# A change to a kernel

A Trainium2 kernel in raw Bass. Each change is traced through the code before it is run; then its result is given, and at the end why.

## The inputs

From the reference program:

~~~python
kernel_name = 'mk_perceiver_d1_seqx_r2_0a252a'
~~~

The reference program's inputs, by name, type and shape:

~~~text
x: float32 [1, 512, 1024]
ctx_2048: float32 [1, 8192, 1024]
L0_xattn_Wq: float32 [1024, 1024]
L0_xattn_Wk: float32 [1024, 1024]
L0_xattn_Wv: float32 [1024, 1024]
L0_attn_Wqkv: float32 [3072, 1024]
L0_attn_Wproj: float32 [1024, 1024]
L0_ffn_wq_gate: int32 [2816, 1024]
L0_ffn_s_gate: float32 [2816]
L0_ffn_wq_up: int32 [2816, 1024]
L0_ffn_s_up: float32 [2816]
L0_ffn_wq_down: int32 [1024, 2816]
L0_ffn_s_down: float32 [1024]
~~~

## The kernel

This version passes the check below. Parts that the changes do not touch are left out, as marked.

~~~python
from contextlib import ExitStack
import concourse.bass as bass
from concourse import mybir
F32 = mybir.dt.float32
F16 = mybir.dt.float16
I32 = mybir.dt.int32
ALU = mybir.AluOpType
ACT = mybir.ActivationFunctionType
AX_X = mybir.AxisListType.X
P = 128
ACT_SCALE = 64.0
W_SCALE = 1024.0
HID_SCALE = 16.0
PROD = ACT_SCALE * W_SCALE
RSQRT_MAGIC = 1597463007.0
NEWTON = 3
def build_perceiver(nc, x, ctx_t, wq_t, wkv_t, wqkv_t, wproj_t, wg_t, wu_t, wd_t, s_gate, s_up, s_down, out):
    N, D = x.shape
    CM = ctx_t.shape[3]
    M = ctx_t.shape[0] * CM
    HID = wd_t.shape[0]
    H1, DH1 = 32, D // 32
    H2, DH2 = 16, D // 16
    TT = N // P
    DC = D // P
    MT = CM // P
    NCH = M // CM
    PASSES = 2
    HP = H1 // PASSES
    GP = HP // 4
    UNITS = GP * MT * 2
    STAGES = PASSES * NCH
    HT = HID // P
    KW = HP * DH1
    assert N == 512 and D == 1024 and KW == 512 and M % CM == 0 and HID % P == 0
    with ExitStack() as stack:
        def sb(name, shape, dt):
            return stack.enter_context(nc.sbuf_tensor(name, shape, dt))
        def sem(name):
            return stack.enter_context(nc.semaphore(name))
        KB = 256
        arena = sb("arena", [P, 218 * KB], F32)
        def region(at_kb, kb, dt=F32):
            r = arena[:, int(at_kb * KB):int((at_kb + kb) * KB)]
            return r if dt == F32 else r.bitcast(dt)
        def pair(at_kb, kb, cols):
            v = region(at_kb, kb, F16).rearrange("p (s d c) -> p s d c", s=2, c=cols)
            return v[:, 0], v[:, 1]
        wkv = [pair(32 * p, 32, 2 * KW) for p in range(PASSES)]
        qT = [region(64 + 16 * p, 16, F16).rearrange("p (h n) -> p h n", n=N) for p in range(PASSES)]
        kT = [region(96 + 8 * b, 8, F16).rearrange("p (h m) -> p h m", m=CM) for b in range(2)]
        values = [region(112 + 4 * b, 4).rearrange("p (t c) -> p t c", c=KW) for b in range(2)]
        ctx_f = region(120, 8).rearrange("p (d m) -> p d m", m=CM)
        ctx_hl = [pair(128 + 8 * b, 8, CM) for b in range(2)]
        keys = [region(144 + 2 * t, 2).rearrange("p (h d) -> p h d", d=DH1) for t in range(MT)]
        keys_sq = region(148, 2).rearrange("p (h d) -> p h d", d=DH1)
        key_stack = [region(150 + 4 * t, 4, F16).rearrange("p (h s d) -> p h s d", s=4, d=DH1) for t in range(MT)]
        probs = [region(158 + 4 * b, 4) for b in range(2)]
        prob_sum = region(166, 32)
        att = region(198, 16).rearrange("p (g n) -> p g n", n=N)
        x_a = region(166, 16).rearrange("p (t c) -> p t c", c=D)
        xa_hl = pair(182, 16, N)
        norm_a = [region(198 + 4 * b, 4) for b in range(2)]
        q_raw = [region(206 + 4 * b, 4).rearrange("p (h d) -> p h d", d=DH1) for b in range(2)]
        q_sq = region(150, 4).rearrange("p (h d) -> p h d", d=DH1)
        q_stack = [region(96 + 8 * b, 8, F16).rearrange("p (h s d) -> p h s d", s=4, d=DH1) for b in range(2)]
        wq = pair(32, 32, D)
        x1 = region(64, 16).rearrange("p (t c) -> p t c", c=D)
        wqkv = [pair(at_, 32, D) for at_ in (0, 32, 166)]
        wproj = pair(0, 32, D)
# ... lines 71 to 80 left out
        w_stage = [region(112 + 4 * b, 4) for b in range(4)]
        ring = [[pair(166 + 8 * r + 4 * m, 4, P) for m in range(2)] for r in range(4)]
        w_down = [pair(4 * j if j < 16 else 140 + 4 * (j - 16), 4, D) for j in range(HT)]
        hid_at = [96 + 2 * j for j in range(8)] + [128 + 2 * j for j in range(6)] + [198 + 2 * j for j in range(8)]
        hid = [pair(a, 2, N) for a in hid_at]
        s_down_b = region(214, 4)
        silu_b = [region(164, 2), sb("silu1", [P, N], F32)[:, :]]
        sg = sb("sg", [P, HT], F32)
        su = sb("su", [P, HT], F32)
        slots = [region(a, 4) for a in (214, 158, 162, 120, 124)]
        ident = sb("ident", [P, P], F32)
        ident16 = sb("ident16", [P, P], F16)
        ones = sb("ones", [P, DH1], F32)
        bn = sb("bn", [P, 2, 6], F32)
        mv = sb("mv", [P, TT, 2], F32)
        nt_v = sb("nt_v", [P, 32], F32)
# ... lines 97 to 102 left out
        ps = stack.enter_context(nc.psum_tensor("ps", [P, 8, 512], F32))
        SCORES, OUTS, WORK = 0, 4, 6
# ... lines 105 to 111 left out
        w_split = sem("w_split")
        dve_step = sem("dve_step")
        normed = sem("normed")
        front_ready = sem("front_ready")
# ... lines 116 to 118 left out
        work_out = sem("work_out")
# ... lines 120 to 122 left out
        key_sq_ready = sem("key_sq_ready")
        key_rs_ready = sem("key_rs_ready")
# ... lines 125 to 128 left out
        probs_ready = sem("probs_ready")
        probs_summed = sem("probs_summed")
        pv_done = sem("pv_done")
        outs_added = sem("outs_added")
# ... lines 133 to 165 left out
                q_order += [("q", t, h) for h in range(2)]
            if t >= 1:
                q_order += [("qt", t - 1, b) for b in range(H1 // 8)]
        for n, task in enumerate(q_order):
            work_no[task] = n
        W0 = len(q_order)
        TASKS = [("K", 0, 0), ("K", 1, 0), ("V", 0, 0), ("T", 0, 0), ("T", 0, 1), ("T", 1, 0), ("T", 1, 1), ("V", 1, 0)]
        NT = len(TASKS)
        def chunk_items():
            out_ = []
            for n, (kind, _, _) in enumerate(TASKS):
                count, cost = (8, 0.25) if kind == "T" else (3 * DC, 1.0)
                out_ += [(n, i, cost, i == count - 1) for i in range(count)]
            return out_
        items = chunk_items()
        total = sum(i[2] for i in items)
        per_step, done, at = [[] for _ in range(UNITS)], 0.0, 0
        for it in items:
            while done >= total / UNITS * (at + 1) - 1e-9 and at < UNITS - 1:
                at += 1
            per_step[at].append(it)
            done += it[2]
        task_end = {it[0]: u for u, its in enumerate(per_step) for it in its if it[3]}
        FRONT_LN1 = 0
        FRONT_DEN = FRONT_LN1 + 2 * TT
        FRONT_BACK = FRONT_DEN + PASSES * GP
        FRONT_LN2 = FRONT_BACK + 2 * TT
        FRONT_LN3 = FRONT_LN2 + 2 * TT
        w_jobs = []
# ... lines 195 to 199 left out
                               len(w_jobs) % 3))
        W_Q, W_KV, W_KV2, W_END = 0, DC, 2 * DC, 3 * DC
        W_SA = W_END
        for part in range(3):
            for d in range(DC):
                w_jobs.append((wqkv_t[d * P:(d + 1) * P, part * D:(part + 1) * D], wqkv[part][0][:, d],
                               wqkv[part][1][:, d], 0 if part == 0 else (0, 3, 4)[len(w_jobs) % 3]))
        W_PROJ = len(w_jobs)
        for d in range(DC):
            w_jobs.append((wproj_t[d * P:(d + 1) * P, :], wproj[0][:, d], wproj[1][:, d], (0, 3, 4)[len(w_jobs) % 3]))
        slot_use = []
        for j, job in enumerate(w_jobs):
            slot_use.append(sum(1 for k in w_jobs[:j] if k[3] == job[3]))
        slot_before = [max([k for k in range(j) if w_jobs[k][3] == w_jobs[j][3]], default=None) for j in range(len(w_jobs))]
        def unit(u):
            g, rest = divmod(u, 2 * MT)
            t, pr = divmod(rest, 2)
            return g, t, 4 * g + 2 * pr
        ctx_v = ctx_t.rearrange("c p d m -> c p (d m)")
        x_v = x.rearrange("(t p) c -> t p c", p=P)
        def at_least(eng, s, n):
            if not isinstance(n, int) or n > 0:
                eng.wait_ge(s, n)
        def stages(eng, emit):
            for p in range(PASSES):
                base = p * NCH
                emit(base, 0, p)
                emit(base + 1, 1, p)
                with eng.Fori(0, (NCH - 4) // 2) as i:
                    for b in range(2):
                        emit(i * 2 + (base + 2 + b), b, p)
                emit(base + NCH - 2, 0, p)
                emit(base + NCH - 1, 1, p)
        def last_of_pass(s):
            return isinstance(s, int) and s % NCH == NCH - 1
        def first_of_pass(s):
            return isinstance(s, int) and s % NCH == 0
        def pass_of_next(s, p):
            return p + 1 if last_of_pass(s) else p
        W_STEPS = (4, 7, 10, 13)
        W1 = W0 + NT * STAGES
        SA_UNITS = H2 * TT
        SA_LAG = 3
# ... lines 243 to 248 left out
        F_AHEAD = 8
        CODE_SCALE = 2.0 ** -14
        GU_SCALE = 1.0 / (CODE_SCALE * ACT_SCALE)
        def f_dest(job):
            m, j = job
            if m == "down":
                return [v.rearrange("p a c -> p (a c)") for v in w_down[j]]
            return [v.rearrange("p a c -> p (a c)") for v in ring[j % 4][m == "up"]]
        def f_turn(j):
            return [f_no[job] for job in [("down", j), ("gate", j + 4), ("up", j + 4)] if job in f_no]
        def after_sp(sp, load_w):
            sp.wait_ge(ctx_split, STAGES)
            for j in range(W_SA + DC, len(w_jobs)):
                load_w(j)
            sp.dma_start(sg[:, :], s_gate).then_inc(scales_loaded, 16)
            sp.dma_start(su[:, :], s_up).then_inc(scales_loaded, 16)
            sp.wait_ge(w_split, len(w_jobs))
            sp.dma_start(s_down_b, s_down.to_broadcast([P, D])).then_inc(scales_loaded, 16)
            for n, (m, j) in enumerate(f_jobs):
                src = {"gate": lambda: wg_t[j].rearrange("p d c -> p (d c)"),
                       "up": lambda: wu_t[j].rearrange("p d c -> p (d c)"),
                       "down": lambda: wd_t[j * P:(j + 1) * P, :]}[m]()
                at_least(sp, f_split, n - 3)
                sp.dma_start(w_stage[n % 4].bitcast(I32), src).then_inc(f_loaded[n % 4], 16)
            for t in range(TT):
                for h in range(2):
                    sp.wait_ge(down_out, 2 * t + h + 1)
                    sp.dma_start(out[t * P:(t + 1) * P, 512 * h:512 * h + 512], x1[:, t, 512 * h:512 * h + 512])\
                        .then_inc(stored, 16)
            sp.wait_ge(stored, 16 * 2 * TT)
        def after_pool(pool):
            pool.wait_ge(att_ready, PASSES * GP)
            nc.gpsimd.memset(mask, 0.0).then_inc(mask_ready, 1)
            pool.wait_ge(mask_ready, 1)
            diagonal = mask[:, 3 * P:4 * P]
            nc.gpsimd.affine_select(out=diagonal, in_=diagonal, compare_op=ALU.is_ge, fill=-1e30, base=0,
                                    pattern=[[-1, P]], channel_multiplier=1).then_inc(mask_ready, 1)
            for j in range(HT):
                pool.wait_ge(hid_hi, j + 1)
                nc.gpsimd.tensor_tensor(hid[j][1][:, 0], silu_b[j % 2], hid[j][0][:, 0], ALU.subtract).then_inc(hid_split, 1)
        def after_act(act, split_w, ln_hi):
            for k in range(2 * TT):
                ln_hi(k // 2, k % 2, FRONT_LN2 + k, 1, xb_hl[0])
            for n in range(3 * DC):
                part, c = divmod(n, DC)
                act.wait_ge(work_ready, W1 + n + 1)
                dst = (q2T[:, c], k2T[:, c], v2[:, c // 2, 512 * (c % 2):512 * (c % 2) + 512])[part]
                nc.scalar.activation(dst, ps[:, WORK + n % 2, :], ACT.Copy, scale=1.0 / PROD).then_inc(work_out, 1)
                split_w(W_SA + DC + n)
            for k in range(SA_UNITS + 9):
                if k < SA_UNITS:
                    L = (k % TT + 1) * P
                    act.wait_ge(sa_masked, k + 1)
                    at_least(act, sa_turned, k - 3)
                    nc.scalar.activation(sa_p[k % 4][:, 0:L], ps[:, k % 4, 0:L], ACT.Exp, bias=sa_neg[:, k:k + 1],
                                         scale=DH2 ** -0.5, accum_out=sa_sum[:, k:k + 1]).then_inc(sa_exp, 1)
                m = k - SA_LAG
                if 0 <= m < SA_UNITS:
                    h, t = divmod(m, TT)
                    act.wait_ge(sa_turned, m + 1)
                    at_least(act, sa_pv, h - 1)
                    nc.scalar.activation(sa_pT[h % 2][:, 0:t + 1, t * P:(t + 1) * P],
                                         ps[:, WORK + m % 2, 0:(t + 1) * P].rearrange("p (k n) -> p k n", n=P),
                                         ACT.Copy).then_inc(sa_turned_out, 1)
                if k >= 16 and k % 8 == 0 or k == SA_UNITS + 8:
                    i = k // 8 - 2
                    act.wait_ge(sa_pv, 2 * i + 2)
                    nc.scalar.activation(sa_out[0][:, i], ps[:, OUTS + i % 2, :], ACT.Copy,
                                         scale=ACT_SCALE).then_inc(sa_out_hi, 1)
            def f_high(n):
                act.wait_ge(f_value, n + 1)
                nc.scalar.activation(f_dest(f_jobs[n])[0], w_stage[n % 4], ACT.Copy).then_inc(f_hi, 1)
# ... lines 321 to 338 left out
        def after_dve(dve, step, split_w, layernorm):
# ... lines 340 to 349 left out
            for k in range(SA_UNITS + 9):
                if k < SA_UNITS:
                    L = (k % TT + 1) * P
# ... lines 353 to 358 left out
                if 1 <= k <= SA_UNITS:
                    m = k - 1
                    L = (m % TT + 1) * P
# ... lines 362 to 370 left out
            def f_float(n):
                dve.wait_ge(f_loaded[n % 4], 16 * (n // 4 + 1))
                nc.vector.tensor_scalar(w_stage[n % 4], w_stage[n % 4].bitcast(I32), -128.0, CODE_SCALE, ALU.add,
                                        ALU.mult).then_inc(f_value, 1)
            def f_low(n):
                hi, lo = f_dest(f_jobs[n])
                dve.wait_ge(f_hi, n + 1)
                nc.vector.tensor_tensor(lo, w_stage[n % 4], hi, ALU.subtract).then_inc(f_split, 1)
# ... lines 379 to 412 left out
        def after_pe(pe, transpose_tokens, split_product):
# ... lines 414 to 489 left out
            pe.wait_ge(hid_split, HT)
            pe.wait_ge(f_split, len(f_jobs))
            for k in range(2 * TT):
                t, h = divmod(k, 2)
# ... lines 494 to 501 left out
        def _(sp):
            for t in range(TT):
                sp.dma_start(x_a[:, t], x_v[t]).then_inc(x_loaded[t], 16)
            def load_w(j):
                src, _, _, slot = w_jobs[j]
                if slot_before[j] is not None:
                    sp.wait_ge(w_split, slot_before[j] + 1)
                sp.dma_start(slots[slot], src).then_inc(w_loaded[slot], 16)
            def load_ctx(c, chunk):
                at_least(sp, ctx_split, c)
                sp.dma_start(region(120, 8), ctx_v[bass.ds(chunk, 1)].rearrange("c p x -> (c p) x"))\
                    .then_inc(ctx_loaded, 16)
# ... lines 514 to 519 left out
            load_ctx(2, 2)
            with sp.Fori(0, NCH - 3) as i:
                load_ctx(i + 3, i + 3)
            for k in range(3):
                load_ctx(NCH + k, k)
            sp.wait_ge(scores_ready, NCH * UNITS)
            sp.dma_start(x1, x.rearrange("(t p) c -> p t c", p=P)).then_inc(x_again, 16)
            load_w(W_END)
            load_ctx(NCH + 3, 3)
            for j in range(W_END + 1, W_SA + DC):
                load_w(j)
            with sp.Fori(0, NCH - 4) as i:
                load_ctx(i + (NCH + 4), i + 4)
            after_sp(sp, load_w)
        @block.gpsimd
        def _(pool):
            nc.gpsimd.memset(ident[:, :], 0.0).then_inc(ident_ready, 1)
            nc.gpsimd.memset(ident16[:, :], 0.0).then_inc(ident_ready, 1)
            nc.gpsimd.memset(ones[:, :], 1.0).then_inc(ident_ready, 1)
            pool.wait_ge(ident_ready, 3)
            for m in (ident, ident16):
                nc.gpsimd.affine_select(out=m[:, :], in_=m[:, :], compare_op=ALU.not_equal, fill=1.0, base=0,
                                        pattern=[[-1, P]], channel_multiplier=1).then_inc(ident_ready, 1)
            def key_tile(c, t):
                n = c * MT + t
                pool.wait_ge(work_out, c * NT + (W0 + t + 1))
                at_least(pool, key_rs_ready, n)
                nc.gpsimd.tensor_tensor(keys_sq, keys[t], keys[t], ALU.mult).then_inc(key_sq_ready, 1)
                pool.wait_ge(key_rs_ready, n + 1)
                nc.gpsimd.tensor_tensor(keys[t], keys[t], rs_key[t][:, :].unsqueeze(2).to_broadcast([P, HP, DH1]),
                                        ALU.mult).then_inc(key_normed, 1)
                pool.wait_ge(key_hi, n + 1)
                nc.gpsimd.tensor_tensor(key_stack[t][:, :, 1::2, :],
                                        keys[t].unsqueeze(2).to_broadcast([P, HP, 2, DH1]),
                                        key_stack[t][:, :, 0::2, :], ALU.subtract).then_inc(key_stacked, 1)
            def stage(s, b, p):
                if isinstance(s, int) and s + 1 >= STAGES:
                    return
                for t in range(MT):
                    key_tile(s + 1, t)
# ... lines 560 to 564 left out
        def _(act):
            def split_w(j):
                src, hi, _, slot = w_jobs[j]
                act.wait_ge(w_loaded[slot], 16 * (slot_use[j] + 1))
                nc.scalar.activation(hi, slots[slot], ACT.Copy, scale=W_SCALE).then_inc(w_hi_ready, 1)
            def ln_hi(t, q, front, ln, hi):
                act.wait_ge(front_ready, front + 1)
                nc.scalar.activation(hi[:, 4 * q:4 * q + 4, t * P:(t + 1) * P],
                                     ps[:, front % 4, :].rearrange("p (d n) -> p d n", n=P), ACT.Copy,
                                     scale=ACT_SCALE).then_inc(ln_hi_ready, 1)
            def ctx_hi(c, b):
                act.wait_ge(ctx_loaded, (c + 1) * 16)
                nc.scalar.activation(ctx_hl[b][0], ctx_f, ACT.Copy, scale=ACT_SCALE).then_inc(ctx_hi_ready, 1)
            def copy_out(c, n, b):
                kind, t, h = TASKS[n]
                no = c * NT + (W0 + n)
                bank = WORK + (W0 + n) % 2
                act.wait_ge(work_ready, no + 1)
                if kind == "K":
                    at_least(act, key_stacked, c * MT + (t - 1))
                    nc.scalar.activation(keys[t], ps[:, bank, :].rearrange("p (h d) -> p h d", d=DH1), ACT.Copy,
                                         scale=1.0 / PROD).then_inc(work_out, 1)
                elif kind == "V":
                    nc.scalar.activation(values[b][:, t], ps[:, bank, :], ACT.Copy,
                                         scale=1.0 / PROD).then_inc(work_out, 1)
                else:
                    nc.scalar.activation(kT[b][:, 8 * h:8 * h + 8, t * P:(t + 1) * P],
                                         ps[:, bank, :].bitcast(F16).rearrange("p (h m) -> p h m", m=P),
                                         ACT.Copy).then_inc(work_out, 1)
            def key_high(c, t):
                act.wait_ge(key_normed, c * MT + (t + 1))
                nc.scalar.activation(key_stack[t][:, :, 0::2, :], keys[t].unsqueeze(2).to_broadcast([P, HP, 2, DH1]),
                                     ACT.Copy).then_inc(key_hi, 1)
# ... lines 598 to 602 left out
            for task in q_order:
                kind, t, h = task
                no = work_no[task]
                act.wait_ge(work_ready, no + 1)
                bank = ps[:, WORK + no % 2, :]
                if kind == "q":
                    if t >= 2 and h == 0:
                        act.wait_ge(q_stacked, t - 1)
                    nc.scalar.activation(q_raw[t % 2][:, 16 * h:16 * h + 16], bank.rearrange("p (h d) -> p h d", d=DH1),
                                         ACT.Copy, scale=1.0 / PROD).then_inc(work_out, 1)
                    split_w(W_KV + 2 * t + h)
                    if h == 1:
                        if t == 0:
                            ctx_hi(0, 0)
                        if t == 2:
                            ctx_hi(1, 1)
                        act.wait_ge(q_normed, t + 1)
                        nc.scalar.activation(q_stack[t % 2][:, :, 0:2, :],
                                             q_raw[t % 2].unsqueeze(2).to_broadcast([P, H1, 2, DH1]),
                                             ACT.Copy).then_inc(q_hi, 1)
                else:
                    dst = qT[8 * h // HP][:, 8 * h % HP:8 * h % HP + 8, t * P:(t + 1) * P]
                    nc.scalar.activation(dst, bank.bitcast(F16).rearrange("p (h m) -> p h m", m=P),
                                         ACT.Copy).then_inc(work_out, 1)
            for n in range(NT):
                copy_out(0, n, 0)
# ... lines 629 to 631 left out
            def stage(s, b, p):
                project = not (isinstance(s, int) and s + 1 >= STAGES)
                for u in range(UNITS):
                    n = s * UNITS + u
                    if isinstance(s, int) and s == 0 and u == 0:
                        act.wait_ge(w_split, W_END)
                    act.wait_ge(scores_ready, n + 1)
                    at_least(act, pv_done, n - 1)
                    at_least(act, probs_summed, n - 1)
                    nc.scalar.activation(probs[u % 2], ps[:, SCORES + 2 * (u % 2):SCORES + 2 * (u % 2) + 2, :]
                                         .rearrange("p a n -> p (a n)"), ACT.Exp,
                                         scale=DH1 ** -0.5 / ACT_SCALE ** 2).then_inc(probs_ready, 1)
                    if isinstance(s, int) and s in (NCH, NCH + 1) and u in W_STEPS:
                        split_w(W_SA + (s - NCH) * 4 + W_STEPS.index(u))
                    if not project:
                        continue
                    if u == 1 and not (isinstance(s, int) and s + 2 >= STAGES):
                        ctx_hi(s + 2, b)
                    for k in range(NT):
                        if task_end[k] == u:
                            copy_out(s + 1, k, 1 - b)
                    for t in range(MT):
                        if task_end[t] + 3 == u:
                            key_high(s + 1, t)
# ... lines 656 to 658 left out
        def _(dve):
            step_no = [0]
            def step(ins):
                ins.then_inc(dve_step, 1)
                step_no[0] = step_no[0] + 1
                dve.wait_ge(dve_step, step_no[0])
            def rsqrt(v, cols, res):
                y, t = nt_y[:, 0:cols], nt_t[:, 0:cols]
                step(nc.vector.tensor_scalar(y.bitcast(I32), v.bitcast(I32), -0.5, RSQRT_MAGIC, ALU.mult, ALU.add))
                for k in range(NEWTON):
                    step(nc.vector.tensor_tensor(t, y, y, ALU.mult))
                    step(nc.vector.scalar_tensor_tensor(t, t, -0.5, v, ALU.mult, ALU.mult))
                    last = nc.vector.scalar_tensor_tensor(res if k == NEWTON - 1 else y, t, 1.5, y, ALU.add, ALU.mult)
                    if k < NEWTON - 1:
                        step(last)
                return last
            def split_w(j):
                src, hi, lo, slot = w_jobs[j]
                dve.wait_ge(w_hi_ready, j + 1)
                nc.vector.scalar_tensor_tensor(lo, slots[slot], W_SCALE, hi, ALU.mult, ALU.subtract).then_inc(w_split, 1)
            def ctx_lo(c, b):
                dve.wait_ge(ctx_hi_ready, c + 1)
                nc.vector.scalar_tensor_tensor(ctx_hl[b][1], ctx_f, ACT_SCALE, ctx_hl[b][0], ALU.mult,
                                               ALU.subtract).then_inc(ctx_split, 1)
            def ln_tile(t, ln, src, norm, front):
                for k in range(2):
                    step(nc.vector.bn_stats(bn[:, k, :], src[:, t, 512 * k:512 * k + 512]))
                step(nc.vector.bn_aggr(mv[:, t, :], bn[:, :, :]))
                step(nc.vector.tensor_scalar(nt_v[:, 0:1], mv[:, t, 1:2], 1e-5, None, ALU.add))
                step(rsqrt(nt_v[:, 0:1], 1, rs_ln[:, t:t + 1]))
                if t >= 2:
                    dve.wait_ge(front_ready, front + 2 * (t - 1))
                nc.vector.tensor_scalar(norm[t % 2], src[:, t], mv[:, t, 0:1], rs_ln[:, t:t + 1], ALU.subtract,
                                        ALU.mult).then_inc(normed, 1)
            def ln_lo(t, q, front, ln, hl):
                dve.wait_ge(ln_hi_ready, ln * 2 * TT + 2 * t + q + 1)
                at = (slice(None), slice(4 * q, 4 * q + 4), slice(t * P, (t + 1) * P))
                nc.vector.scalar_tensor_tensor(hl[1][at], ps[:, front % 4, :].rearrange("p (d n) -> p d n", n=P),
                                               ACT_SCALE, hl[0][at], ALU.mult, ALU.subtract).then_inc(front_free, 1)
            def layernorm(ln, src, norm, hl, front, tile_ready):
                for t in range(TT + 1):
                    if t < TT:
                        tile_ready(t)
                        ln_tile(t, ln, src, norm, front)
                    if t >= 1:
                        for q in range(2):
                            ln_lo(t - 1, q, front + 2 * (t - 1) + q, ln, hl)
            def key_stats(c, t):
                dve.wait_ge(key_sq_ready, c * MT + (t + 1))
                v = nt_v[:, 0:HP]
                step(nc.vector.reduce_sum(v, keys_sq, axis=AX_X))
                step(nc.vector.tensor_scalar(v, v, 1.0 / (DH1 * ACT_SCALE ** 2), 1e-6 / ACT_SCALE ** 2, ALU.mult, ALU.add))
                rsqrt(v, HP, rs_key[t][:, :]).then_inc(key_rs_ready, 1)
            layernorm(0, x_a, norm_a, xa_hl, FRONT_LN1, lambda t: dve.wait_ge(x_loaded[t], 16))
            for j in range(W_Q, W_KV):
                split_w(j)
            for t in range(TT):
                raw = q_raw[t % 2]
                dve.wait_ge(work_out, work_no["q", t, 1] + 1)
                step(nc.vector.tensor_tensor(q_sq, raw, raw, ALU.mult))
                step(nc.vector.reduce_sum(nt_v[:, :], q_sq, axis=AX_X))
# ... lines 720 to 722 left out
                nc.vector.tensor_tensor(raw, raw, rs_q[:, :].unsqueeze(2).to_broadcast([P, H1, DH1]),
                                        ALU.mult).then_inc(q_normed, 1)
                for h in range(2):
                    split_w(W_KV + 2 * t + h)
# ... lines 727 to 734 left out
                if n in (1, 2):
                    key_stats(0, n - 1)
                split_w(W_KV2 + n)
            steps0 = step_no[0]
            STEPS = MT * (3 + 3 * NEWTON - 1)
            def add_outs(count, p, g, bank, first):
                at_least(dve, pv_done, (count + 1) * (2 * MT))
                at_least(dve, outs_added, count)
                if first:
                    ins = nc.vector.tensor_copy(att[:, p * GP + g], ps[:, bank, :])
                else:
                    ins = nc.vector.tensor_tensor(att[:, p * GP + g], ps[:, bank, :], att[:, p * GP + g], ALU.add)
                ins.then_inc(outs_added, 1)
            def stage(s, b, p):
                project = not (isinstance(s, int) and s + 1 >= STAGES)
                step_no[0] = s * STEPS + steps0
                first = first_of_pass(s)
                second = isinstance(s, int) and s % NCH == 1
                for u in range(UNITS):
                    g, t, head = unit(u)
                    n = s * UNITS + u
                    dve.wait_ge(probs_ready, n + 1)
                    at_least(dve, probs_summed, n - 1)
                    acc = prob_sum[:, head * N:(head + 2) * N]
                    if first and t == 0:
                        ins = nc.vector.tensor_copy(acc, probs[u % 2])
                    else:
                        ins = nc.vector.tensor_tensor(acc, acc, probs[u % 2], ALU.add)
                    ins.then_inc(probs_summed, 1)
                    if u % 4 == 1 and not (first and u == 1):
                        g = (u - 2) // 4 % GP
                        add_outs(s * GP + (u - 2) // 4, p, g, OUTS + g % 2, (first and u > 1) or (second and u == 1))
                    if isinstance(s, int) and s in (NCH, NCH + 1) and u in W_STEPS:
                        split_w(W_SA + (s - NCH) * 4 + W_STEPS.index(u))
                    if not project:
                        continue
                    if u == 2 and not (isinstance(s, int) and s + 2 >= STAGES):
                        ctx_lo(s + 2, b)
                    for t in range(MT):
                        if task_end[t] + 1 == u:
                            key_stats(s + 1, t)
                if last_of_pass(s):
                    add_outs(s * GP + GP - 1, p, GP - 1, OUTS + (GP - 1) % 2, False)
                    for g in range(GP):
                        front = FRONT_DEN + p * GP + g
                        dve.wait_ge(front_ready, front + 1)
                        nc.vector.reciprocal(rden, ps[:, front % 4, :]).then_inc(front_free, 1)
                        dve.wait_ge(front_free, front + 1)
                        at_least(dve, outs_added, (s + 1) * GP)
                        nc.vector.tensor_tensor(att[:, p * GP + g], att[:, p * GP + g], rden, ALU.mult)\
                            .then_inc(att_ready, 1)
                        dve.wait_ge(att_ready, p * GP + g + 1)
            stages(dve, stage)
            after_dve(dve, step, split_w, layernorm)
        @block.tensor
        def _(pe):
            def transpose_tokens(front0, norm, ln):
                for t in range(TT):
                    pe.wait_ge(normed, ln * TT + t + 1)
                    for q in range(2):
                        f = front0 + 2 * t + q
                        at_least(pe, front_free, f - 3)
                        for k in range(4):
                            d = 4 * q + k
                            last = nc.tensor.transpose(ps[:, f % 4, k * P:(k + 1) * P], norm[t % 2][:, d * P:(d + 1) * P],
                                                       ident[:, :])
                        last.then_inc(front_ready, 1)
            def split_product(dst, left, right, i, last_item):
                d, k = divmod(i, 3)
                a, b_ = ((0, 0), (0, 1), (1, 0))[k]
                return nc.tensor.matmul(dst, left[a](d), right[b_](d), start=(i == 0), stop=last_item)
            pe.wait_ge(ident_ready, 5)
            transpose_tokens(FRONT_LN1, norm_a, 0)
            pe.wait_ge(w_split, W_KV)
            pe.wait_ge(front_free, FRONT_LN1 + 2 * TT)
            for task in q_order:
# ... lines 811 to 820 left out
                        pe.wait_ge(q_stacked, t + 1)
                    for k in range(8):
                        last = nc.tensor.transpose(ps[:, WORK + no % 2, :].bitcast(F16)[:, k * P:(k + 1) * P],
                                                   q_stack[t % 2][:, 8 * h + k].rearrange("p s d -> p (s d)"), ident16[:, :])
                last.then_inc(work_ready, 1)
            def chunk_item(c, b, p, item):
                n, i, _, ends = item
                kind, t, h = TASKS[n]
                bank = ps[:, WORK + (W0 + n) % 2, :]
                if i == 0:
                    pe.wait_ge(work_out, c * NT + (W0 + n - 1))
                    if n == 0:
                        pe.wait_ge(ctx_split, c + 1)
                    if kind == "T" and h == 0:
                        pe.wait_ge(key_stacked, c * MT + (t + 1))
                if kind == "T":
                    ins = nc.tensor.transpose(bank.bitcast(F16)[:, i * P:(i + 1) * P],
                                              key_stack[t][:, 8 * h + i].rearrange("p s d -> p (s d)"), ident16[:, :])
                else:
                    w0 = 0 if kind == "K" else KW
                    left = [lambda d, v=v: v[:, d, t * P:(t + 1) * P] for v in ctx_hl[b]]
                    right = [lambda d, v=v: v[:, d, w0:w0 + KW] for v in wkv[p]]
                    ins = split_product(bank, left, right, i, ends)
                if ends:
                    ins.then_inc(work_ready, 1)
            def times_values(u, b, p, count):
                g, t, head = unit(u)
                if u % 4 == 0:
                    at_least(pe, outs_added, count - 1)
                for k in range(2):
                    j = (head + k) % 4
                    last = nc.tensor.matmul(ps[32 * j:32 * j + 32, OUTS + g % 2, :],
                                            values[b][:, t, (head + k) * DH1:(head + k + 1) * DH1],
                                            probs[u % 2][:, k * N:(k + 1) * N], start=(t == 0), stop=(t == MT - 1))
                last.then_inc(pv_done, 1)
            pe.wait_ge(w_split, W_KV2)
            for it in items:
                chunk_item(0, 0, 0, it)
            def stage(s, b, p):
                project = not (isinstance(s, int) and s + 1 >= STAGES)
                for u in range(UNITS):
                    g, t, head = unit(u)
                    n = s * UNITS + u
                    if u == 0:
                        pe.wait_ge(work_out, s * NT + (W0 + NT - 1))
                        if first_of_pass(s):
                            at_least(pe, front_free, FRONT_DEN + p * GP)
                    at_least(pe, probs_ready, n - 1)
                    for k in range(2):
                        last = nc.tensor.matmul(ps[:, SCORES + 2 * (u % 2) + k, :],
                                                kT[b][:, head + k, t * P:(t + 1) * P], qT[p][:, head + k, :],
                                                start=True, stop=True)
                    last.then_inc(scores_ready, 1)
                    if u >= 2:
                        if u == 2:
                            pe.wait_ge(work_out, (s + 1) * NT + W0)
                        times_values(u - 2, b, p, s * GP + (u - 2) // 4)
                    elif not first_of_pass(s):
                        times_values(UNITS + u - 2, 1 - b, p, s * GP - 1)
                    if project:
                        if u == 0 and last_of_pass(s):
                            pe.wait_ge(w_split, W_END)
                        for it in per_step[u]:
                            chunk_item(s + 1, 1 - b, pass_of_next(s, p), it)
                if last_of_pass(s):
                    for u in (UNITS - 2, UNITS - 1):
                        pe.wait_ge(probs_ready, s * UNITS + u + 1)
                        times_values(u, b, p, s * GP + GP - 1)
                    pe.wait_ge(probs_summed, (s + 1) * UNITS)
                    for g in range(GP):
                        f = FRONT_DEN + p * GP + g
                        for j in range(4):
                            head = 4 * g + j
                            last = nc.tensor.matmul(ps[32 * j:32 * j + 32, f % 4, :], ones[:, :],
                                                    prob_sum[:, head * N:(head + 1) * N], start=True, stop=True)
                        last.then_inc(front_ready, 1)
            stages(pe, stage)
            after_pe(pe, transpose_tokens, split_product)
def laid_out(inputs):
    import numpy as np
    def tiles(w, cols):
        d, c = w.shape
        return w.reshape(d // 128, 128, c // cols, cols).transpose(2, 1, 0, 3)
# ... lines 904 to 920 left out
def kernel(**inputs):
# ... lines 922 to 927 left out
    for name, a in laid_out(inputs).items():
        a = np.ascontiguousarray(a)
        arrays["in_" + name] = a
        args.append(nc.dram_tensor("in_" + name, a.shape, mb.dt.from_np(a.dtype), kind="ExternalInput").ap())
    shape = tuple(np.asarray(inputs["x"]).shape)
    args.append(nc.dram_tensor("out_0", shape[1:], mb.dt.float32, kind="ExternalOutput").ap())
# ... lines 934 to 937 left out
~~~

## The check

Each version is built for the chip and then run in the instruction-level simulator with its race detector on. The run must end, and the outputs must be finite and agree with the reference within bounds. A version can fail by a data race, a semaphore race, a deadlock, NaN or inf, wrong values, a read of memory that it has not written, or a refusal by the build. The simulator fills memory that was never written with NaN and refuses most reads of bytes that still belong to an earlier tile. The race detector takes semaphore waits and drains, with what follows from them, as order. Queue order serves between TensorE's matmuls and transposes, except in the row-tile case below; on another engine it does not order a compute instruction's write after an earlier compute instruction's read, whatever the distance. It also counts as data races, when nothing orders them, two engines on one PSUM bank and 32-partition quadrant, reads included; two matmuls from different row tiles of one tiling mode into one bank and quadrant; and two Pool instructions in which different Q7 cores both read or both write the same 16 partitions, the cores being counted from each operand's start partition. A wait on an engine's compute instruction covers its earlier compute instructions. Most reads of SBUF or PSUM bytes last written under another tensor's name are refused, padding included.

## Change 1, to the kernel above

~~~diff
--- before.py
+++ after.py
@@ -39,7 +39,7 @@
         def sem(name):
             return stack.enter_context(nc.semaphore(name))
         KB = 256
-        arena = sb("arena", [P, 218 * KB], F32)
+        arena = sb("arena", [P, 220 * KB], F32)
         def region(at_kb, kb, dt=F32):
             r = arena[:, int(at_kb * KB):int((at_kb + kb) * KB)]
             return r if dt == F32 else r.bitcast(dt)
@@ -53,11 +53,11 @@
         ctx_f = region(120, 8).rearrange("p (d m) -> p d m", m=CM)
         ctx_hl = [pair(128 + 8 * b, 8, CM) for b in range(2)]
         keys = [region(144 + 2 * t, 2).rearrange("p (h d) -> p h d", d=DH1) for t in range(MT)]
-        keys_sq = region(148, 2).rearrange("p (h d) -> p h d", d=DH1)
-        key_stack = [region(150 + 4 * t, 4, F16).rearrange("p (h s d) -> p h s d", s=4, d=DH1) for t in range(MT)]
-        probs = [region(158 + 4 * b, 4) for b in range(2)]
-        prob_sum = region(166, 32)
-        att = region(198, 16).rearrange("p (g n) -> p g n", n=N)
+        key_stack = [region(148 + 4 * t, 4, F16).rearrange("p (h s d) -> p h s d", s=4, d=DH1) for t in range(MT)]
+        keys_sq = [region(148 + 4 * t, 2).rearrange("p (h d) -> p h d", d=DH1) for t in range(MT)]
+        probs = [region(156 + 4 * b, 4) for b in range(4)]
+        prob_sum = region(172, 32)
+        att = region(204, 16).rearrange("p (g n) -> p g n", n=N)
         x_a = region(166, 16).rearrange("p (t c) -> p t c", c=D)
         xa_hl = pair(182, 16, N)
         norm_a = [region(198 + 4 * b, 4) for b in range(2)]
@@ -84,10 +84,10 @@
         hid_at = [96 + 2 * j for j in range(8)] + [128 + 2 * j for j in range(6)] + [198 + 2 * j for j in range(8)]
         hid = [pair(a, 2, N) for a in hid_at]
         s_down_b = region(214, 4)
-        silu_b = [region(164, 2), sb("silu1", [P, N], F32)[:, :]]
+        silu_b = [region(164, 2), region(218, 2)]
         sg = sb("sg", [P, HT], F32)
         su = sb("su", [P, HT], F32)
-        slots = [region(a, 4) for a in (214, 158, 162, 120, 124)]
+        slots = [region(a, 4) for a in (214, 158, 162, 120, 124, 64, 68)]
         ident = sb("ident", [P, P], F32)
         ident16 = sb("ident16", [P, P], F16)
         ones = sb("ones", [P, DH1], F32)
@@ -169,23 +169,17 @@
         for n, task in enumerate(q_order):
             work_no[task] = n
         W0 = len(q_order)
-        TASKS = [("K", 0, 0), ("K", 1, 0), ("V", 0, 0), ("T", 0, 0), ("T", 0, 1), ("T", 1, 0), ("T", 1, 1), ("V", 1, 0)]
+        TASKS = [("K", 0, 0), ("K", 1, 0), ("T", 0, 0), ("T", 0, 1), ("V", 0, 0), ("T", 1, 0), ("T", 1, 1), ("V", 1, 0)]
+        TASK_BANK = [0, 1, 1, 1, 0, 0, 0, 1]
+        TASK_FREE = [-1, 0, 2, 3, 1, 5, 6, 4]
         NT = len(TASKS)
-        def chunk_items():
-            out_ = []
-            for n, (kind, _, _) in enumerate(TASKS):
-                count, cost = (8, 0.25) if kind == "T" else (3 * DC, 1.0)
-                out_ += [(n, i, cost, i == count - 1) for i in range(count)]
-            return out_
-        items = chunk_items()
-        total = sum(i[2] for i in items)
-        per_step, done, at = [[] for _ in range(UNITS)], 0.0, 0
-        for it in items:
-            while done >= total / UNITS * (at + 1) - 1e-9 and at < UNITS - 1:
-                at += 1
-            per_step[at].append(it)
-            done += it[2]
-        task_end = {it[0]: u for u, its in enumerate(per_step) for it in its if it[3]}
+        products = [(TASKS.index((kind, t, 0)), i, i == 3 * DC - 1) for kind in "KV" for t in range(MT) for i in range(3 * DC)]
+        PER_STEP = len(products) // UNITS
+        T_STEPS = {9: ("T", 0, 0), 10: ("T", 0, 1), 13: ("T", 1, 0), 14: ("T", 1, 1)}
+        per_step = [products[u * PER_STEP:(u + 1) * PER_STEP] +
+                    [(TASKS.index(T_STEPS[u]), i, i == 7) for i in range(8) if u in T_STEPS] for u in range(UNITS)]
+        task_end = {it[0]: u for u, its in enumerate(per_step) for it in its if it[2]}
+        assert sorted(task_end, key=task_end.get) == list(range(NT))
         FRONT_LN1 = 0
         FRONT_DEN = FRONT_LN1 + 2 * TT
         FRONT_BACK = FRONT_DEN + PASSES * GP
@@ -203,10 +197,10 @@
         for part in range(3):
             for d in range(DC):
                 w_jobs.append((wqkv_t[d * P:(d + 1) * P, part * D:(part + 1) * D], wqkv[part][0][:, d],
-                               wqkv[part][1][:, d], 0 if part == 0 else (0, 3, 4)[len(w_jobs) % 3]))
+                               wqkv[part][1][:, d], 5 + d % 2 if part == 0 else (3, 4, 0)[(len(w_jobs) - W_SA - DC) % 3]))
         W_PROJ = len(w_jobs)
         for d in range(DC):
-            w_jobs.append((wproj_t[d * P:(d + 1) * P, :], wproj[0][:, d], wproj[1][:, d], (0, 3, 4)[len(w_jobs) % 3]))
+            w_jobs.append((wproj_t[d * P:(d + 1) * P, :], wproj[0][:, d], wproj[1][:, d], (3, 4, 0)[(len(w_jobs) - W_SA - DC) % 3]))
         slot_use = []
         for j, job in enumerate(w_jobs):
             slot_use.append(sum(1 for k in w_jobs[:j] if k[3] == job[3]))
@@ -259,6 +253,8 @@
         def after_sp(sp, load_w):
             sp.wait_ge(ctx_split, STAGES)
             for j in range(W_SA + DC, len(w_jobs)):
+                if j == W_SA + DC + 2:
+                    sp.wait_ge(front_ready, FRONT_LN2)
                 load_w(j)
             sp.dma_start(sg[:, :], s_gate).then_inc(scales_loaded, 16)
             sp.dma_start(su[:, :], s_up).then_inc(scales_loaded, 16)
@@ -523,11 +519,13 @@
             for k in range(3):
                 load_ctx(NCH + k, k)
             sp.wait_ge(scores_ready, NCH * UNITS)
+            load_w(W_END)
+            load_w(W_END + 1)
+            load_ctx(NCH + 3, 3)
+            for j in range(W_END + 2, W_SA + DC):
+                load_w(j)
+            sp.wait_ge(w_split, W_SA + DC)
             sp.dma_start(x1, x.rearrange("(t p) c -> p t c", p=P)).then_inc(x_again, 16)
-            load_w(W_END)
-            load_ctx(NCH + 3, 3)
-            for j in range(W_END + 1, W_SA + DC):
-                load_w(j)
             with sp.Fori(0, NCH - 4) as i:
                 load_ctx(i + (NCH + 4), i + 4)
             after_sp(sp, load_w)
@@ -543,8 +541,7 @@
             def key_tile(c, t):
                 n = c * MT + t
                 pool.wait_ge(work_out, c * NT + (W0 + t + 1))
-                at_least(pool, key_rs_ready, n)
-                nc.gpsimd.tensor_tensor(keys_sq, keys[t], keys[t], ALU.mult).then_inc(key_sq_ready, 1)
+                nc.gpsimd.tensor_tensor(keys_sq[t], keys[t], keys[t], ALU.mult).then_inc(key_sq_ready, 1)
                 pool.wait_ge(key_rs_ready, n + 1)
                 nc.gpsimd.tensor_tensor(keys[t], keys[t], rs_key[t][:, :].unsqueeze(2).to_broadcast([P, HP, DH1]),
                                         ALU.mult).then_inc(key_normed, 1)
@@ -578,7 +575,7 @@
             def copy_out(c, n, b):
                 kind, t, h = TASKS[n]
                 no = c * NT + (W0 + n)
-                bank = WORK + (W0 + n) % 2
+                bank = WORK + TASK_BANK[n]
                 act.wait_ge(work_ready, no + 1)
                 if kind == "K":
                     at_least(act, key_stacked, c * MT + (t - 1))
@@ -636,9 +633,9 @@
                     if isinstance(s, int) and s == 0 and u == 0:
                         act.wait_ge(w_split, W_END)
                     act.wait_ge(scores_ready, n + 1)
-                    at_least(act, pv_done, n - 1)
-                    at_least(act, probs_summed, n - 1)
-                    nc.scalar.activation(probs[u % 2], ps[:, SCORES + 2 * (u % 2):SCORES + 2 * (u % 2) + 2, :]
+                    at_least(act, pv_done, s * (UNITS // 2) + (u // 2 - 1))
+                    at_least(act, probs_summed, n - 3)
+                    nc.scalar.activation(probs[u % 4], ps[:, SCORES + 2 * (u % 2):SCORES + 2 * (u % 2) + 2, :]
                                          .rearrange("p a n -> p (a n)"), ACT.Exp,
                                          scale=DH1 ** -0.5 / ACT_SCALE ** 2).then_inc(probs_ready, 1)
                     if isinstance(s, int) and s in (NCH, NCH + 1) and u in W_STEPS:
@@ -706,7 +703,7 @@
             def key_stats(c, t):
                 dve.wait_ge(key_sq_ready, c * MT + (t + 1))
                 v = nt_v[:, 0:HP]
-                step(nc.vector.reduce_sum(v, keys_sq, axis=AX_X))
+                step(nc.vector.reduce_sum(v, keys_sq[t], axis=AX_X))
                 step(nc.vector.tensor_scalar(v, v, 1.0 / (DH1 * ACT_SCALE ** 2), 1e-6 / ACT_SCALE ** 2, ALU.mult, ALU.add))
                 rsqrt(v, HP, rs_key[t][:, :]).then_inc(key_rs_ready, 1)
             layernorm(0, x_a, norm_a, xa_hl, FRONT_LN1, lambda t: dve.wait_ge(x_loaded[t], 16))
@@ -738,7 +735,7 @@
             steps0 = step_no[0]
             STEPS = MT * (3 + 3 * NEWTON - 1)
             def add_outs(count, p, g, bank, first):
-                at_least(dve, pv_done, (count + 1) * (2 * MT))
+                at_least(dve, pv_done, (count + 1) * MT)
                 at_least(dve, outs_added, count)
                 if first:
                     ins = nc.vector.tensor_copy(att[:, p * GP + g], ps[:, bank, :])
@@ -757,9 +754,9 @@
                     at_least(dve, probs_summed, n - 1)
                     acc = prob_sum[:, head * N:(head + 2) * N]
                     if first and t == 0:
-                        ins = nc.vector.tensor_copy(acc, probs[u % 2])
+                        ins = nc.vector.tensor_copy(acc, probs[u % 4])
                     else:
-                        ins = nc.vector.tensor_tensor(acc, acc, probs[u % 2], ALU.add)
+                        ins = nc.vector.tensor_tensor(acc, acc, probs[u % 4], ALU.add)
                     ins.then_inc(probs_summed, 1)
                     if u % 4 == 1 and not (first and u == 1):
                         g = (u - 2) // 4 % GP
@@ -824,11 +821,11 @@
                                                    q_stack[t % 2][:, 8 * h + k].rearrange("p s d -> p (s d)"), ident16[:, :])
                 last.then_inc(work_ready, 1)
             def chunk_item(c, b, p, item):
-                n, i, _, ends = item
+                n, i, ends = item
                 kind, t, h = TASKS[n]
-                bank = ps[:, WORK + (W0 + n) % 2, :]
+                bank = ps[:, WORK + TASK_BANK[n], :]
                 if i == 0:
-                    pe.wait_ge(work_out, c * NT + (W0 + n - 1))
+                    pe.wait_ge(work_out, c * NT + (W0 + TASK_FREE[n]))
                     if n == 0:
                         pe.wait_ge(ctx_split, c + 1)
                     if kind == "T" and h == 0:
@@ -843,49 +840,51 @@
                     ins = split_product(bank, left, right, i, ends)
                 if ends:
                     ins.then_inc(work_ready, 1)
-            def times_values(u, b, p, count):
-                g, t, head = unit(u)
-                if u % 4 == 0:
+            def times_values(q, b, p, count):
+                g, t, head = unit(2 * q)
+                if t == 0:
                     at_least(pe, outs_added, count - 1)
-                for k in range(2):
-                    j = (head + k) % 4
+                for j in range(4):
                     last = nc.tensor.matmul(ps[32 * j:32 * j + 32, OUTS + g % 2, :],
-                                            values[b][:, t, (head + k) * DH1:(head + k + 1) * DH1],
-                                            probs[u % 2][:, k * N:(k + 1) * N], start=(t == 0), stop=(t == MT - 1))
+                                            values[b][:, t, (head + j) * DH1:(head + j + 1) * DH1],
+                                            probs[(2 * q + j // 2) % 4][:, j % 2 * N:(j % 2 + 1) * N],
+                                            start=(t == 0), stop=(t == MT - 1))
                 last.then_inc(pv_done, 1)
             pe.wait_ge(w_split, W_KV2)
-            for it in items:
-                chunk_item(0, 0, 0, it)
+            for its in per_step:
+                for it in its:
+                    chunk_item(0, 0, 0, it)
             def stage(s, b, p):
                 project = not (isinstance(s, int) and s + 1 >= STAGES)
                 for u in range(UNITS):
                     g, t, head = unit(u)
                     n = s * UNITS + u
                     if u == 0:
-                        pe.wait_ge(work_out, s * NT + (W0 + NT - 1))
+                        pe.wait_ge(work_out, s * NT + (W0 + 4))
                         if first_of_pass(s):
                             at_least(pe, front_free, FRONT_DEN + p * GP)
+                    if u == 2:
+                        pe.wait_ge(work_out, s * NT + (W0 + 7))
+                    if u == 5:
+                        pe.wait_ge(work_out, s * NT + (W0 + 8))
                     at_least(pe, probs_ready, n - 1)
                     for k in range(2):
                         last = nc.tensor.matmul(ps[:, SCORES + 2 * (u % 2) + k, :],
                                                 kT[b][:, head + k, t * P:(t + 1) * P], qT[p][:, head + k, :],
                                                 start=True, stop=True)
                     last.then_inc(scores_ready, 1)
-                    if u >= 2:
-                        if u == 2:
-                            pe.wait_ge(work_out, (s + 1) * NT + W0)
-                        times_values(u - 2, b, p, s * GP + (u - 2) // 4)
-                    elif not first_of_pass(s):
-                        times_values(UNITS + u - 2, 1 - b, p, s * GP - 1)
+                    if u % 2 and u >= 3:
+                        times_values((u - 3) // 2, b, p, s * GP + (u - 3) // 4)
+                    elif u == 1 and not first_of_pass(s):
+                        times_values(UNITS // 2 - 1, 1 - b, p, s * GP - 1)
                     if project:
                         if u == 0 and last_of_pass(s):
                             pe.wait_ge(w_split, W_END)
                         for it in per_step[u]:
                             chunk_item(s + 1, 1 - b, pass_of_next(s, p), it)
                 if last_of_pass(s):
-                    for u in (UNITS - 2, UNITS - 1):
-                        pe.wait_ge(probs_ready, s * UNITS + u + 1)
-                        times_values(u, b, p, s * GP + GP - 1)
+                    pe.wait_ge(probs_ready, (s + 1) * UNITS)
+                    times_values(UNITS // 2 - 1, b, p, s * GP + GP - 1)
                     pe.wait_ge(probs_summed, (s + 1) * UNITS)
                     for g in range(GP):
                         f = FRONT_DEN + p * GP + g
~~~

### Trace

1. Hunks in order.
   - The arena grows from 218 to 220 KiB.
   - `key_stack[t]` sits at 148+4t, `keys_sq[t]` in its first 2 KiB, four `probs` at 156–172, `prob_sum` at 172–204, `att` at 204–220.
   - `silu_b[1]` moves into 218–220. Slots 5 and 6 are added at 64 and 68.
   - `TASKS` is reordered, with `TASK_BANK`, `TASK_FREE` and a new `per_step`.
   - Jobs of wqkv and wproj change slots. SP gains a `front_ready` wait, and the `x1` DMA moves later.
   - Pool loses one `key_rs_ready` wait.
   - ScalarE waits on `pv_done` in pairs. `add_outs` counts pairs.
   - PE issues four value matmuls per pair and has new `work_out` waits.

2. Space. The arena gains 2·1024 bytes per partition, and `silu1`, [P, 512] F32 = 2048 bytes, goes. The sum is unchanged.

3. Constants. GP = 4 and UNITS = 16 give MT = 2, NT = 8. `q_order` holds 8 "q" and 16 "qt" tasks, so W0 = 24, if its hidden loop head runs t to TT; the last two tasks use work banks 0 and 1. There are 96 products, 6 per step. K0 ends at u = 3, K1 at 7, V0 at 11, V1 at 15; the T tasks run at 9, 10, 13, 14. `task_end` is therefore 3, 7, 9, 10, 11, 13, 14, 15, ascending, so the assert holds and `work_ready` counts tasks in index order.

4. Can two tasks meet in a work bank? `pe.wait_ge(work_out, c * NT + (W0 + TASK_FREE[n]))`:
   - K0 (bank 0) waits for W0−1: T11 of the chunk before, or q task 22.
   - K1 (bank 1) waits for W0: the earlier V1, or task 23.
   - T00 (bank 1) waits for W0+2, K1 copied; T01 for W0+3.
   - V0 (bank 0) waits for W0+1, K0 copied.
   - T10 (bank 0) waits for W0+5, V0 copied; T11 for W0+6.
   - V1 (bank 1) waits for W0+4, T01 copied.

   Each names the bank's previous occupant. V0 is open in bank 0 at u = 8..11 while transposes use bank 1, and V1 in bank 1 at 12..15 while they use bank 0. By the Trainium skill, `first_mm` clears bits of its own 2 KiB bank only, so no open sum is harmed.

5. Does the K chain stall? ScalarE copies K0 at u = 3, DVE runs `key_stats` at 4, ScalarE `key_high` at 6, and PE needs `key_stacked` at 9. For tile 1 the steps are 7, 8, 10, 13. V1 at 12 needs the T01 copy of ScalarE's u = 10. Every producer lies at an earlier unit and none of them waits on a later one.

6. The prologue. PE runs chunk 0 in the new order, and T00, now index 2, needs `key_high(0, 0)`. The body after `copy_out(0, n, 0)` is left out. DVE's visible `if n in (1, 2): key_stats(0, n - 1)` suits a `key_high` after copy 1. If the hidden one came only after copy 2, ScalarE would wait on T00 for ever. The printed lines do not show that, so it stays a residual risk.

7. Does `keys_sq[t]` trample `key_stack[t]`? Pool writes it after `work_out` reaches c·8+W0+t+1. That copy followed PE's K product of chunk c, which PE completes after the T transposes of chunk c−1; the Trainium skill says matmuls complete in program order. Those transposes waited for `key_stacked`, so Pool's own earlier read and write are ordered too. The next overwrite, `key_high`, waits for `key_normed`, which follows `key_rs_ready`, which follows DVE's stepped `reduce_sum`. The removed Pool wait for n repeats the previous tile's `n + 1` wait. In the prologue `q_sq` (150–154) meets `keys_sq[1]` (152–154), but ScalarE waited for `q_normed` before its K copies.

8. Probs, four deep. ScalarE writes `probs[u % 4]` after `pv_done >= 8s + u//2 - 1` and `probs_summed >= n - 3`. Unit n−4 lies in pair 8s+u//2−2, complete at exactly that count, and its sum makes n−3. At u = 4 pair 0 is needed, which PE issues at u = 3; at u = 2 the old pair 7, issued at u = 1; at u = 0 pair 6, issued at the old u = 15. No cycle appears. Score banks stay two deep behind `probs_ready >= n - 1`.

9. `times_values(q)`: `unit(2 * q)` gives head = 4g, t = q % 2. Columns j = 0, 1 take unit 2q and j = 2, 3 unit 2q+1, matching `probs[(2 * q + j // 2) % 4]`. At u = 3 PE has waited for probs_ready 16s+2; at u = 1 of the next stage for 16(s+1). The epilogue waits for all 16. Each output is its own quadrant, with `start` at t = 0.

10. The `att` accumulation. `(count + 1) * MT` = 2(count+1) pairs, right for two tiles. Counts at u = 3..15 are 0,0,1,1,2,2,3 and the next u = 1 takes s·4−1. The t = 0 wait for `count - 1` frees the bank used two groups earlier. DVE at u = 5 waits for pair 1, issued at PE u = 5; pair 2 needs the group that DVE adds at u = 1. This closes.

11. PE's stage waits. u = 0 needs W0+4 (T00, T01) and scores t = 0 for u = 0, 1. u = 2 needs W0+7 (T10, T11, also V0). u = 5 needs W0+8 (V1), just before pair 1 reads `values[b][:, 1]`. The last stage finds these counts already reached in the stage before it.

12. New overlaps at start-up. `probs`, `prob_sum` and `att` lie over slots 0–2, `x_a`, `xa_hl`, `norm_a` and `q_raw`. ScalarE's `act.wait_ge(w_split, W_END)` precedes the first `probs` write, and DVE's writes follow `probs_ready`; PE's q products were complete before their copies. Ordered.

13. Slots 5 and 6 over `qT[0]`. SP waits for `scores_ready` NCH·UNITS first. Splits run at stages NCH and NCH+1, u = 4, 7, 10, 13. `load_ctx(NCH + 3, 3)` waits for the split of NCH+2 at stage NCH, u = 2, and is issued before any wait on a slot split, so ScalarE's ctx_hi at stage NCH+1, u = 1 is fed. `x1` lands after `w_split` W_SA+DC, when both readers are past. Context NCH+4 is then loaded for stage NCH+2. No cycle. The `w_loaded` list's length is on a left-out line.

14. Slot 0 (214–218) inside `att`. Its first late use is job W_SA+DC+2, after `front_ready >= FRONT_LN2` = 24: 8 LN1, 8 denominators, 8 back transposes, the last readers of `att` as far as shown. ScalarE wants that job only after its LN2 copies, at n = 2, and part 0's eight jobs are complete, so nothing waits backward. Slots 3 and 4 follow `ctx_split` STAGES.

15. Late tenants. `silu_b[1]` (218–220) and `s_down_b` come long after `att` dies. `wqkv[2]` over `prob_sum` is written after n = 8. The buffers on lines 71 to 80 are not visible, but the only ground that `att` gains is 214–220, whose shown earlier tenant is slot 0.

16. Nothing shown fails. The riskiest access is the slot 0 DMA over `att`, closed by `sp.wait_ge(front_ready, FRONT_LN2)`. The hidden prologue order of `key_high` is the main remaining doubt, and would hang if wrong. The forecast is a pass.

Verdict before the run: it passes the check (chance of passing: 83 in 100).

### Result

The version passed the check.

## Why change 1 passed

A near version failed with a data race:

~~~text
RaceCondition: Single-core race (core 0)
READ(arena) without proper synchronization with prior op WRITE(arena) that updates w_loaded0 to 144, but this READ only waited on w_loaded0 >= 128. The prior op is SDMA packets on HWDGE queue of SP (qSPDynamicHW) engines 0,1,2,3,4,5,6,7,8,9,10,11,12,13,14,15 (#101 on engine 0).
Prior Instruction I-165 :  SP DMACopy wait:S[w_split]>=22 out=[dt.float32@arena_set+54784:[[56320, 128], [1, 1024]]] in=[dt.float32@in_wqkv_t_set+1024:[[3072, 128], [1, 1024]]] queue=qSPDynamicHW mode=Copy oob_is_err=True cce_op=AluOpType.bypass single_packet=False ant_dge_precooked=True  update:S[w_loaded0]+=16
[cut]
~~~

From that version to this one:

~~~diff
--- before.py
+++ after.py
@@ -198,8 +198,8 @@
             for d in range(DC):
                 w_jobs.append((wqkv_t[d * P:(d + 1) * P, part * D:(part + 1) * D], wqkv[part][0][:, d],
-                               wqkv[part][1][:, d], 5 + d % 2 if part == 0 else (3, 4, 0)[len(w_jobs) % 3]))
+                               wqkv[part][1][:, d], 5 + d % 2 if part == 0 else (3, 4, 0)[(len(w_jobs) - W_SA - DC) % 3]))
         W_PROJ = len(w_jobs)
         for d in range(DC):
-            w_jobs.append((wproj_t[d * P:(d + 1) * P, :], wproj[0][:, d], wproj[1][:, d], (3, 4, 0)[len(w_jobs) % 3]))
+            w_jobs.append((wproj_t[d * P:(d + 1) * P, :], wproj[0][:, d], wproj[1][:, d], (3, 4, 0)[(len(w_jobs) - W_SA - DC) % 3]))
         slot_use = []
         for j, job in enumerate(w_jobs):
~~~

The place most exposed is slot 0. It lies at 214–218 KiB, and the change moves `att` to 204–220, so a late weight load into slot 0 overwrites live `att`. SP holds it back with `sp.wait_ge(front_ready, FRONT_LN2)`, that is 24 = 8 + 8 + 8, but only before `j == W_SA + DC + 2`, job 34. The guard works only if no earlier job of that loop uses slot 0. With `(3, 4, 0)[(len(w_jobs) - W_SA - DC) % 3]`, jobs 32, 33, 34 take slots 3, 4, 0, so it does.

The near version indexes by `len(w_jobs) % 3`. 32 % 3 = 2, so job 32 takes slot 0 and is issued before the guard, after only `ctx_split` STAGES. I-165 is that load: 54784 / 256 = 214, source offset 1024 is part 1, `w_split>=22` is job 21's split plus one, and 144 = 16·9 is the ninth use of the slot. The reader waited for 128 only, the first eight loads. The message, as printed, does not name it; by the code it is likely a later read of `att` groups 5 or 6, which lie at 214–218, such as the one in `add_outs`.

The rule is the check's: semaphore waits and what follows from them give order. `ctx_split` STAGES is reached before the last stage's `att` work, so it orders nothing there.

On a chip. No chip run of this version is shown, and a pass in the simulator leaves that open.

The trace in hindsight. The forecast was right. Step 14 decided it: it named job W_SA+DC+2 as slot 0's first late use and FRONT_LN2 = 24; a recount, (34 − 32) % 3 = 2, which selects slot 0, agrees. That is the very pairing whose loss breaks the near version. It took the back transposes as the last `att` readers "as far as shown", resting on left-out `after_pe` lines. Step 6 left open where the prologue issues `key_high(0, 0)`; the result settles that nothing hangs there. Step 13's unseen `w_loaded` list and step 15's buffers on lines 71 to 80 also stayed open; the pass settles both under this check.

To carry over. When a staging slot comes to lie inside a live buffer and one wait guards a fixed job index, compute the slot of every job that can be issued before that index while the buffer is live and confirm that none is the overlapping slot.
